# A change to a kernel

A Trainium2 kernel in Tile for eight cores. Each change is traced through the code before it is run; then its result is given, and at the end why.

## The inputs

From the reference program:

~~~python
kernel_name = 'mk_macaron_d1_jaxref_r8_ecfd3b'
~~~

The reference program's inputs, by name, type and shape, before any split over the cores:

~~~text
L0_attn_x: bfloat16 [8, 256, 128]
L0_attn_Wq: bfloat16 [512, 128]
L0_attn_Wk: bfloat16 [512, 128]
L0_attn_Wv: bfloat16 [1024, 128]
L0_attn_Wg: bfloat16 [1024, 128]
L0_attn_Wo: bfloat16 [128, 1024]
L0_attn_gn_weight: bfloat16 [1024]
L0_attn_gn_bias: bfloat16 [1024]
L0_ffn_ln1_g: bfloat16 [128]
L0_ffn_ln1_b: bfloat16 [128]
L0_ffn_w_qkv: bfloat16 [128, 384]
L0_ffn_b_qkv: bfloat16 [384]
L0_ffn_w_o: bfloat16 [128, 128]
L0_ffn_b_o: bfloat16 [128]
L0_ffn_ln2_g: bfloat16 [128]
L0_ffn_ln2_b: bfloat16 [128]
L0_ffn_gate_w: bfloat16 [128, 8]
L0_ffn_gate_b: bfloat16 [8]
L0_ffn_W1: bfloat16 [8, 128, 512]
L0_ffn_b1: bfloat16 [8, 512]
L0_ffn_W2: bfloat16 [8, 512, 128]
L0_ffn_b2: bfloat16 [8, 128]
~~~

## The kernel

This version passes the check below.

~~~python
from types import SimpleNamespace
import numpy as np
import ml_dtypes
import concourse.bass as bass
import concourse.tile as tile
from concourse import mybir
F32 = mybir.dt.float32
BF = mybir.dt.bfloat16
I32 = mybir.dt.int32
AF = mybir.ActivationFunctionType
ALU = mybir.AluOpType
AX = mybir.AxisListType
EPS = 1e-5
LIMIT = 60.0
SC = 8.0 ** -0.5
CF = 0.25
KB = 1.0 / (128.0 * CF)
MESH = ("core_a", "core_b", "hbm")
def input_shard_spec():
    return {"L0_attn_x": (MESH, None, None)}
def _tables():
    p = np.arange(128)
    t = np.arange(256, dtype=np.float64)
    inv = 1.0 / 10000.0 ** ((p % 32) * 2 / 64.0)
    ang = t[None, :] * inv[:, None]
    sgn = np.where(p % 64 < 32, -1.0, 1.0)[:, None]
    tab = np.zeros((128, 4, 2, 2, 256))
    for ot in range(4):
        h = ot * 2 + p // 64
        s = np.log2(1.0 - 2.0 ** (-5.0 - h))
        gq = 2.0 ** (t[None, :] * s[:, None]) / 8.0
        gk = 2.0 ** (-t[None, :] * s[:, None])
        tab[:, ot, 0, 0] = np.cos(ang) * gq
        tab[:, ot, 0, 1] = np.sin(ang) * gq * sgn
        tab[:, ot, 1, 0] = np.cos(ang) * gk
        tab[:, ot, 1, 1] = np.sin(ang) * gk * sgn
    return tab.reshape(128, -1).astype(np.float32).astype(ml_dtypes.bfloat16)
def kernel(tc, ins, outs):
    nc = tc.nc
    out = outs[0]
    I = {k.replace("L0_", ""): v for k, v in ins.items()}
    with tc.sbuf_pool(name="w", bufs=1) as W, tc.sbuf_pool(name="act", bufs=1) as P, \
            tc.sbuf_pool(name="rot", bufs=3) as R2, tc.sbuf_pool(name="hid", bufs=5) as RH, \
            tc.psum_pool(name="pa", bufs=2) as PA, tc.psum_pool(name="pb", bufs=4) as PB:
        cnt = [0]
        def pa(dt=F32):
            cnt[0] += 1
            return PA.tile([128, 1024], dt, tag="A", name=f"pa{cnt[0]}")
        def pb(dt=F32, n=512):
            cnt[0] += 1
            return PB.tile([128, n], dt, tag="B", name=f"pb{cnt[0]}")
        def sb(shape, dt, name):
            cnt[0] += 1
            return P.tile(shape, dt, name=f"{name}_{cnt[0]}")
        def wt(shape, dt, name):
            return W.tile(shape, dt, name=name)
        with tc.manual_schedule():
            body(nc, tc, I, W, R2, RH, pa, pb, sb, wt)
            x3 = body.x3
            every = W.tile([128, 8, 2, 128], BF, name="every")
            with tc.collective(replica_groups=[list(range(8))], shared_outs=[every[:]], sems=2) as cc:
                for a in range(2):
                    cc.remote_dma_broadcast_einops(every[:, :, a, :], x3[:, 128 * a:128 * a + 128],
                                                   remote_sem=cc.sems[a], repeat="R p f -> S p R f")
                for a in range(2):
                    cc.wait_inc(cc.sems[a], 16, acquire=[every[:, :, a, :]])
        nc.sync.dma_start(out=out[:, :, :].rearrange("r (p a) d -> p r a d", a=2), in_=every[:])
def body(nc, tc, I, W, R2, RH, pa, pb, sb, wt):
    V, S, G, T = nc.vector, nc.scalar, nc.gpsimd, nc.tensor
    with tc.manual_schedule():
        S.preload_act_table_set("natural_log_exp_and_others")
        tab_d = nc.inline_tensor(_tables(), name="tab_d")
        x0 = wt([128, 2, 128], BF, "x0")
        vb = wt([128, 8], BF, "vb")
        vg = wt([8, 2, 128], BF, "vg")
        wqkv = wt([128, 384], BF, "wqkv")
        w1 = wt([128, 8, 512], BF, "w1")
        w2 = wt([128, 8, 4, 128], BF, "w2")
        b1b = wt([128, 8, 512], BF, "b1b")
        woTf = wt([128, 128], BF, "woTf")
        wo_f = wt([128, 128], BF, "wo_f")
        gw_b = wt([128, 8], BF, "gw_b")
        gb_bc = wt([128, 8], BF, "gb_bc")
        b2r = wt([8, 128], BF, "b2r")
        nv = wt([128, 8, 128], BF, "nv")
        wqT = wt([128, 2, 2, 512], BF, "wqT")
        wgT = wt([128, 1024], BF, "wgT")
        tab = wt([128, 4, 2, 2, 256], BF, "tab")
        woT = wt([128, 8, 128], BF, "woT")
        def ld(dst, src):
            nc.sync.dma_start(out=dst, in_=src)
        def ldv(c0, name, n=1):
            nc.sync.dma_start(out=vb[:, c0:c0 + n], in_=I[name].rearrange("(c p) -> p c", p=128),
                              allow_slow_non_contiguous=True)
        def ldt(dst, name):
            nc.sync.dma_start_transpose(out=dst, in_=I[name][:, :])
        def ldw1(e, n):
            e = slice(e, e + n)
            nc.sync.dma_start(out=w1[:, e], in_=I["ffn_W1"][e].rearrange("e d f -> d e f"))
        def ldw2(e, n):
            e = slice(e, e + n)
            nc.sync.dma_start(out=w2[:, e], in_=I["ffn_W2"][e].rearrange("e (p j) d -> p e j d", j=4))
        def ldb1(e, n):
            nc.sync.dma_start(out=b1b[:, e:e + n, :].rearrange("p e f -> p (e f)"),
                              in_=I["ffn_b1"][e:e + n].rearrange("e f -> (e f)").rearrange("(o n) -> o n", o=1)
                              .to_broadcast([128, 512 * n]))
        def ldgb():
            nc.sync.dma_start(out=gb_bc[:],
                              in_=I["ffn_gate_b"].rearrange("(o d) -> o d", o=1).to_broadcast([128, 8]))
        def ldtab(ot):
            nc.sync.dma_start(out=tab[:, ot].rearrange("p b c t -> p (b c t)"), in_=tab_d[:, 1024 * ot:1024 * ot + 1024])
        ones = wt([128, 128], BF, "ones")
        m16 = wt([128, 16], BF, "m16")
        ident = wt([128, 128], BF, "ident")
        epsc = wt([128, 2], F32, "epsc")
        warm = wt([128, 512], BF, "warm")
        M4 = wt([128, 4, 128], BF, "M4")
        m4 = wt([128, 4], BF, "m4")
        cen = wt([128, 128], BF, "cen")
        identf = wt([128, 128], F32, "identf")
        cmask = wt([128, 128], BF, "cmask")
        sel = wt([128, 8, 128], BF, "sel")
        ebig = wt([128, 8, 128], BF, "ebig")
        v9s = [wt([128, 2, 16, 9], BF, f"v9_{i}") for i in range(2)]
        safes = [wt([128, 2, 128], BF, f"safe{i}") for i in range(2)]
        V.memset(ones[:], 1.0)
        def c_m16():
            G.affine_select(out=m16[:], in_=ones[:, 0:16], pattern=[[-8, 16]], compare_op=ALU.is_ge, fill=0.0, base=0,
                            channel_multiplier=1)
            G.affine_select(out=m16[:], in_=m16[:], pattern=[[8, 16]], compare_op=ALU.is_ge, fill=0.0, base=7,
                            channel_multiplier=-1)
        def c_id():
            G.affine_select(out=ident[:], in_=ones[:], pattern=[[-1, 128]], compare_op=ALU.is_equal, fill=0.0, base=0,
                            channel_multiplier=1)
        def c_eps():
            V.memset(epsc[:, 0:1], EPS)
            V.memset(epsc[:, 1:2], EPS * EPS)
        def c_warm():
            V.memset(warm[:], 0.0)
        def c_M4():
            V.tensor_reduce(out=m4[:], in_=m16[:].rearrange("p (g j) -> p j g", j=4), axis=AX.X, op=ALU.max)
            V.tensor_copy(M4[:], m4[:].unsqueeze(2).to_broadcast([128, 4, 128]))
        def heat(n):
            if n:
                wp = pb()
                T.matmul(wp[:], lhsT=warm[:, 0:128], rhs=warm[:], start=True, stop=True)
        vc = wt([128, 7], F32, "vc")
        def col(i):
            return vc[:, i:i + 1]
        def c_vb():
            V.tensor_copy(vc[:, 0:5], vb[:, 0:5])
        def c_v9(n):
            G.memset(v9s[n][:], 1.0)
        def c_idf():
            G.tensor_copy(identf[:], ident[:])
        def c_cen():
            G.tensor_scalar_add(cen[:], ident[:], -1.0 / 128)
        def c_lc():
            G.tensor_copy(vc[:, 5:7], vb[:, 5:7])
            G.tensor_scalar_mul(bkb[:], vb[:, 6:7], KB)
            G.tensor_scalar(LC[:], cen[:], col(5), bkb[:], ALU.mult, ALU.add)
        def c_cb(i):
            c = (4, 6, 7)[i]
            G.tensor_copy(cb_[:, i, :], vb[:, c:c + 1].to_broadcast([128, 128]))
        def c_safe(n):
            G.memset(safes[n][:], 0.0)
        def c_gwg():
            G.tensor_scalar_mul(gwg[:], gw_b[:], col(5))
        def c_ebig():
            G.memset(ebig[:], 0.0)
            G.memset(ebig[:].rearrange("p h c -> p (h c)")[:, 0:1024:129], 1.0 / 128)
        def c_sel():
            G.affine_select(out=sel[:], in_=ones[:].unsqueeze(1).to_broadcast([128, 8, 128]),
                            pattern=[[-1, 8], [0, 128]], compare_op=ALU.is_equal, fill=0.0, base=0,
                            channel_multiplier=1)
        def c_cmask():
            G.affine_select(out=cmask[:], in_=ones[:], pattern=[[1, 128]], compare_op=ALU.is_ge, fill=0.0, base=0,
                            channel_multiplier=-1)
        def copy(eng, dst, src, bias=None):
            if eng is S:
                S.copy(dst, src) if bias is None else S.activation(dst, src, AF.Identity, bias=bias)
            else:
                eng.tensor_copy(dst, src) if bias is None else eng.tensor_scalar_add(dst, src, bias)
        w1a = wt([128, 8, 512], BF, "w1a")
        LC = wt([128, 128], BF, "LC")
        bkb = wt([128, 1], F32, "bkb")
        gwg = wt([128, 8], F32, "gwg")
        bobs = wt([128, 264], F32, "bobs")
        bobc, bob, gbb = bobs[:, 0:128], bobs[:, 128:256], bobs[:, 256:264]
        woc = wt([128, 128], BF, "woc")
        cb_ = wt([128, 3, 128], BF, "colb")
        pp = {}
        def w1m(e):
            pp["w1", e] = ps = pb()
            T.matmul(ps[:], lhsT=LC[:], rhs=w1[:, e, :], start=True, stop=True)
        def w1e(e):
            V.scalar_tensor_tensor(w1a[:, e, :], b1b[:, e, :], KB, pp["w1", e][:], ALU.mult, ALU.add)
        def wocm():
            pp["woc"] = ps = pb()
            T.matmul(ps[:, 0:128], lhsT=woTf[:], rhs=cen[:], start=True, stop=True)
        def woce(eng):
            copy(eng, woc[:], pp["woc"][:, 0:128])
        def smallm():
            pp["small"] = ps = pb()
            T.matmul(ps[:, 0:128], lhsT=cb_[:, 0, :], rhs=woc[:], start=True, stop=False)
            T.matmul(ps[:, 0:128], lhsT=cb_[:, 2, :], rhs=cen[:], start=False, stop=True)
            T.matmul(ps[:, 128:256], lhsT=cb_[:, 0, :], rhs=wo_f[:], start=True, stop=False)
            T.matmul(ps[:, 128:256], lhsT=cb_[:, 2, :], rhs=ident[:], start=False, stop=True)
            T.matmul(ps[:, 256:264], lhsT=cb_[:, 1, :], rhs=gw_b[:], start=True, stop=False)
            T.matmul(ps[:, 256:264], lhsT=ident[:], rhs=gb_bc[:], start=False, stop=True)
        def smalle(eng):
            copy(eng, bobs[:], pp["small"][:, 0:264])
        wvT = wt([128, 8, 128], BF, "wvT")
        wow = wt([128, 8, 128], BF, "wow")
        wob = wt([128, 8, 128], BF, "wob")
        gnc = wt([128, 2, 8], F32, "gnc")
        def rotw(w, s, eng):
            o = wqT[:, w, 0, :].rearrange("p (b s i) -> p b s i", s=2, i=32)
            r = wqT[:, w, 1, :].rearrange("p (b s i) -> p b s i", s=2, i=32)
            copy(eng, r[:, :, s, :], o[:, :, 1 - s, :])
        def wvm(half):
            pp["wv", half] = ps = pb()
            for h in range(4):
                T.matmul(ps[:, 128 * h:128 * h + 128], lhsT=nv[:, 4 * half + h, :], rhs=cen[:], start=True, stop=True)
        def wve(half, eng):
            copy(eng, wvT[:, 4 * half:4 * half + 4, :].rearrange("p a b -> p (a b)"), pp["wv", half][:])
        def gnm():
            pp["gn"] = ps = pb(BF, 1024)
            for i in range(2):
                T.transpose(ps[:, 8 * i:8 * i + 8], vg[:, i, :], ident[0:8, 0:8])
        def gne(eng):
            copy(eng, gnc[:].rearrange("p a b -> p (a b)"), pp["gn"][:, 0:16])
        def wosc(i, k, eng):
            hs = slice(4 * k, 4 * k + 4)
            dst = (wow, wob)[i]
            eng.tensor_tensor(out=dst[:, hs], in0=woT[:, hs],
                              in1=gnc[:, i, hs].unsqueeze(2).to_broadcast([128, 4, 128]), op=ALU.mult)
        def stats(xt, mv, a):
            st = sb([128, 6], F32, "st")
            V.bn_stats(out=st[:], in_=xt[:, a, :])
            V.bn_aggr(out=mv[:, a, :], in_=st[:])
        def rstd(dst, src, scale=1.0, bias=None):
            l = sb([128, src.shape[-1]], F32, "l")
            S.activation(l[:], src, AF.Ln, bias=epsc[:, 0:1] if bias is None else bias, scale=scale)
            S.activation(dst, l[:], AF.Exp, scale=-0.5)
        shared = {"PT": sb([128, 2, 2, 16, 128], BF, "PT"), "q4": sb([128, 2, 4, 128], BF, "q4")}
        def ffn(xin, n, last):
            q_ = lambda a: slice(128 * a, 128 * a + 128)
            mv = sb([128, 2, 2], F32, "mv")
            r2 = sb([128, 2], F32, "r2")
            r1 = sb([128, 2], F32, "r1")
            h = sb([128, 2, 128], BF, "h")
            hT = sb([128, 256], BF, "hT")
            hp, qp = {}, {}
            qs = sb([128, 256], BF, "qs")
            kT = sb([128, 256], BF, "kT")
            q4 = shared["q4"]
            xp = sb([128, 2, 128], F32, "xp")
            v9 = v9s[n]
            def st(a):
                stats(xin, mv, a)
            def rl2(a):
                rstd(r2[:, a:a + 1], mv[:, a, 1:2], 1.0 + EPS, epsc[:, 1:2])
            def rl1():
                rstd(r1[:], mv[:, :, 1])
            def hn(a):
                V.tensor_scalar(h[:, a, :], xin[:, a, :], mv[:, a, 0:1], r2[:, a:a + 1], ALU.subtract, ALU.mult)
            def ht(a):
                hp[a] = pb(BF, 1024)
                T.transpose(hp[a][:, 0:128], h[:, a, :], ident[:])
            def hte(a, eng):
                if eng is S:
                    S.activation(hT[:, q_(a)], hp[a][:, 0:128], AF.Identity, bias=col(1), scale=col(0))
                else:
                    V.tensor_scalar(hT[:, q_(a)], hp[a][:, 0:128], col(0), col(1), ALU.mult, ALU.add)
            def mask_q(a, eng):
                eng.tensor_tensor(out=q4[:, a], in0=M4[:], in1=qs[:, q_(a)].unsqueeze(1).to_broadcast([128, 4, 128]),
                                  op=ALU.mult)
            def qm(a):
                qp[a] = pb()
                T.matmul(qp[a][:, 0:128], lhsT=wqkv[:, 0:128], rhs=hT[:, q_(a)], start=True, stop=True)
            def km(a):
                if a == 0:
                    qp["k"] = pa()
                T.matmul(qp["k"][:, 512 * a:512 * a + 128], lhsT=wqkv[:, 128:256], rhs=hT[:, q_(a)], start=True,
                         stop=True)
            def vm(a):
                if a == 0:
                    qp["v"] = pa()
                T.matmul(qp["v"][:, 512 * a:512 * a + 128], lhsT=hT[:, q_(a)], rhs=wqkv[:, 256:384], start=True,
                         stop=True)
            def xpv(a, eng):
                eng.tensor_scalar(xp[:, a, :], xin[:, a, :], mv[:, a, 0:1], r1[:, a:a + 1], ALU.subtract, ALU.mult)
            def qe(a, eng):
                copy(eng, qs[:, q_(a)], qp[a][:, 0:128], col(2))
            def ke(a, eng):
                copy(eng, kT[:, q_(a)], qp["k"][:, 512 * a:512 * a + 128])
            def ve(a, eng):
                copy(eng, v9[:, a, :, 0:8], qp["v"][:, 512 * a:512 * a + 128].rearrange("p (h d) -> p h d", d=8))
            PT = shared["PT"]
            on = sb([128, 2, 128], BF, "on")
            safe = safes[n]
            fl = sb([128, 1], I32, "fl")
            xpc = sb([128, 2, 128], F32, "xpc")
            bx = sb([128, 2, 128], F32, "bx")
            sps = {}
            def sc(c):
                a, hg, kt = c // 4, (c // 2) % 2, c % 2
                sps[c] = sp = pa()
                for i in range(2):
                    g = 2 * hg + i
                    ps = slice(32 * g, 32 * g + 32)
                    T.matmul(sp[:, 512 * i:512 * i + 512], lhsT=kT[ps, q_(kt)],
                             rhs=q4[ps, a].rearrange("p h q -> p (h q)"), start=True, stop=True)
            def ex(c):
                a, hg, kt = c // 4, (c // 2) % 2, c % 2
                S.activation(PT[:, kt, a, 8 * hg:8 * hg + 8, :].rearrange("p h q -> p (h q)"), sps[c][:], AF.Exp,
                             scale=SC)
            avs = {}
            def av(a, hg):
                if hg == 0:
                    avs[a] = pb()
                v = avs[a][:, 0:144].rearrange("p (h c) -> p h c", c=9)
                for i in range(8 * hg, 8 * hg + 8):
                    for kt in range(2):
                        T.matmul(v[:, i, :], lhsT=PT[:, kt, a, i, :], rhs=v9[:, kt, i, :], start=(kt == 0),
                                 stop=(kt == 1))
            def avn(a, hg):
                v = avs[a][:, 0:144].rearrange("p (h c) -> p h c", c=9)
                hs = slice(8 * hg, 8 * hg + 8)
                rc = sb([128, 8], F32, "rcf")
                V.reciprocal(rc[:], v[:, hs, 8])
                V.tensor_tensor(out=on[:, a, 64 * hg:64 * hg + 64].rearrange("p (h c) -> p h c", c=8),
                                in0=v[:, hs, 0:8], in1=rc[:].unsqueeze(2).to_broadcast([128, 8, 8]), op=ALU.mult)
            def select(a, hs):
                V.copy_predicated(on[:, a, hs], fl[:, 0:1].to_broadcast([128, hs.stop - hs.start]), safe[:, a, hs])
            bd = {}
            def bound1():
                aq = sb([128, 2], F32, "aq")
                V.tensor_reduce(out=aq[:, 0:1], in_=qs[:], axis=AX.X, op=ALU.max, apply_absolute_value=True)
                V.tensor_reduce(out=aq[:, 1:2], in_=kT[:], axis=AX.X, op=ALU.max, apply_absolute_value=True)
                bd["pr"] = sb([128, 128], BF, "pr")
                V.tensor_scalar(bd["pr"][:], ones[:], aq[:, 0:1], aq[:, 1:2], ALU.mult, ALU.mult)
            def bound2m():
                bd["bp"] = bp = pb()
                T.matmul(bp[:, 0:16], lhsT=bd["pr"][:], rhs=m16[:], start=True, stop=True)
            def bound2e():
                bm = sb([128, 1], F32, "bm")
                V.tensor_reduce(out=bm[:], in_=bd["bp"][:, 0:16], axis=AX.X, op=ALU.max)
                V.tensor_scalar(fl[:], bm[:], LIMIT / SC, None, ALU.is_gt)
            def fallback():
                rv = nc.values_load(fl[0:1, 0:1], min_val=0, max_val=1)
                with tc.If(rv != 0):
                    with tc.For_i(0, 16) as hd:
                        sp = pb()
                        tp = pb(BF, 1024)
                        km = R2.tile([128, 256], BF, name="km")
                        V.tensor_tensor(out=km[:], in0=kT[:], in1=m16[:, bass.ds(hd, 1)].to_broadcast([128, 256]),
                                        op=ALU.mult)
                        for a in range(2):
                            T.matmul(sp[:, 0:256], lhsT=qs[:, q_(a)], rhs=km[:], start=True, stop=True)
                            nm = R2.tile([128, 1], F32, name="nm")
                            V.tensor_reduce(out=nm[:], in_=sp[:, 0:256], axis=AX.X, op=ALU.max, negate=True)
                            V.tensor_scalar_mul(nm[:], nm[:], SC)
                            pe = R2.tile([128, 256], BF, name="pe")
                            S.activation(pe[:], sp[:, 0:256], AF.Exp, bias=nm[:], scale=SC)
                            for kt in range(2):
                                T.transpose(tp[:, q_(kt)], pe[:, q_(kt)], ident[:])
                            pt = R2.tile([128, 256], BF, name="pts")
                            V.tensor_copy(pt[:], tp[:, 0:256])
                            avp = sp[:, 256:265]
                            for kt in range(2):
                                T.matmul(avp, lhsT=pt[:, q_(kt)],
                                         rhs=v9[:, kt, bass.ds(hd, 1), :].rearrange("p h c -> p (h c)"),
                                         start=(kt == 0), stop=(kt == 1))
                            rc = R2.tile([128, 1], F32, name="rc")
                            V.reciprocal(rc[:], sp[:, 264:265])
                            V.tensor_scalar_mul(safe[:, a, bass.ds(hd * 8, 8)], sp[:, 256:264], rc[:])
            oT = sb([128, 256], BF, "oT")
            yT, hf, hb = {}, {}, {}
            ops = {}
            def o_T(a):
                ops[a] = pb(BF, 1024)
                T.transpose(ops[a][:, 0:128], on[:, a, :], ident[:])
            def o_e(a, eng):
                copy(eng, oT[:, q_(a)], ops[a][:, 0:128])
            def xpc_(a, eng):
                eng.tensor_tensor(out=xpc[:, a, :], in0=xp[:, a, :], in1=bobc, op=ALU.add)
            def bx_(eng):
                eng.tensor_tensor(out=bx[:], in0=xp[:], in1=bob.unsqueeze(1).to_broadcast([128, 2, 128]), op=ALU.add)
                eng.tensor_scalar_mul(bx[:], bx[:], 0.5)
                eng.tensor_tensor(out=bx[:], in0=bx[:], in1=xin[:], op=ALU.add)
            def y_0(a):
                yT[a] = pb()
                T.matmul(yT[a][:, 0:128], lhsT=xpc[:, a, :], rhs=identf[:], start=True, stop=False)
            def y_T(a):
                T.matmul(yT[a][:, 0:128], lhsT=woc[:], rhs=oT[:, q_(a)], start=False, stop=True)
            sy, ys = {}, {}
            def sq(a, eng):
                sy[a] = sb([128, 128], BF, "sqy")
                if eng is S:
                    S.activation(sy[a][:], yT[a][:, 0:128], AF.Square)
                else:
                    ys[a] = sb([128, 128], F32, "ys")
                    V.tensor_copy(ys[a][:], yT[a][:, 0:128])
                    V.tensor_tensor(out=sy[a][:], in0=ys[a][:], in1=ys[a][:], op=ALU.mult)
            def sumsq(a):
                T.matmul(yT[a][:, 128:256], lhsT=ones[:], rhs=sy[a][:], start=True, stop=True)
            rb = {}
            def rs(a):
                rb[a] = sb([128, 128], F32, "rb")
                rstd(rb[a][:], yT[a][:, 128:256], 1.0 / 128)
            def hfe(a):
                hf[a] = sb([128, 128], F32, "hf")
                V.tensor_tensor(out=hf[a][:], in0=yT[a][:, 0:128], in1=rb[a][:], op=ALU.mult)
            def hbe(a, eng):
                hb[a] = sb([128, 128], BF, "hb")
                copy(eng, hb[a][:], hf[a][:], CF)
            lp, ew, acc = {}, {}, sb([128, 2, 128], F32, "acc")
            def gate_mm(a):
                lp[a] = pb()
                T.matmul(lp[a][:, 256:264], lhsT=hf[a][:], rhs=gwg[:], start=True, stop=True)
            gt, ge = {}, {}
            def gate1(a):
                gt[a] = sb([128, 16], F32, "lg")
                V.tensor_tensor(out=gt[a][:, 0:8], in0=lp[a][:, 256:264], in1=gbb, op=ALU.add)
                V.max(out=gt[a][:, 8:16], in_=gt[a][:, 0:8])
                ge[a] = sb([128, 10], F32, "eg")
                V.tensor_scalar(ge[a][:], gt[a][:, 0:10], gt[a][:, 8:9], None, ALU.subtract)
            def gexp(a):
                S.activation(ge[a][:], ge[a][:], AF.Exp)
            def gate2(a):
                em = sb([128, 8], F32, "em")
                V.scalar_tensor_tensor(em[:], gt[a][:, 0:8], gt[a][:, 9:10], ge[a][:, 0:8], ALU.is_ge, ALU.mult)
                den = sb([128, 1], F32, "den")
                V.tensor_scalar(den[:], ge[a][:, 9:10], 2.0, 2.0, ALU.mult, ALU.add)
                rd = sb([128, 1], F32, "rd")
                V.reciprocal(rd[:], den[:])
                ew[a] = sb([128, 8], F32, "ew")
                V.tensor_scalar_mul(ew[a][:], em[:], rd[:])
            ewT = {}
            def base1(a):
                T.transpose(lp[a][0:8, 128:256], ew[a][:], identf[:])
            def base1e(a, eng):
                ewT[a] = sb([8, 128], BF, "ewT")
                if eng is S:
                    S.mul(ewT[a][:], lp[a][0:8, 128:256], 2.0)
                else:
                    eng.tensor_scalar_mul(ewT[a][:], lp[a][0:8, 128:256], 2.0)
            def base2(a):
                T.matmul(lp[a][:, 0:128], lhsT=oT[:, q_(a)], rhs=wo_f[:], start=True, stop=False)
                T.matmul(lp[a][:, 0:128], lhsT=ewT[a][:], rhs=b2r[:], start=False, stop=True)
            def base2e(a):
                V.scalar_tensor_tensor(acc[:, a, :], lp[a][:, 0:128], 0.5, bx[:, a, :], ALU.mult, ALU.add)
            up, hid, dn = {}, {}, {}
            def up_(a, u):
                up[a, u] = p = pa()
                for i in range(2):
                    for j in range(4):
                        T.matmul(p[:, 512 * i + 128 * j:512 * i + 128 * j + 128],
                                 lhsT=w1a[:, 2 * u + i, :].rearrange("p (c j) -> p j c", j=4)[:, j, :], rhs=hb[a][:],
                                 start=True, stop=True)
                hid[a, u] = RH.tile([128, 2, 512], BF, name="hid")
            def act(a, u, split):
                hflat = hid[a, u][:].rearrange("p e f -> p (e f)")
                if split:
                    S.activation(hid[a, u][:, 0, :], up[a, u][:, 0:512], AF.Relu)
                    V.tensor_scalar_max(hid[a, u][:, 1, :], up[a, u][:, 512:1024], 0.0)
                else:
                    S.activation(hflat, up[a, u][:], AF.Relu)
            def dn_(a, u):
                dn[a, u] = p = pb()
                for i in range(2):
                    for j in range(4):
                        T.matmul(p[:, q_(i)], lhsT=hid[a, u][:, i, 128 * j:128 * j + 128], rhs=w2[:, 2 * u + i, j, :],
                                 start=(j == 0), stop=(j == 3))
            res = acc if not last else wt([128, 256], BF, "mine")
            def comb(a, e):
                dst = acc[:, a, :]
                if last and e == 7:
                    dst = res[:, q_(a)]
                V.scalar_tensor_tensor(dst, dn[a, e // 2][:, q_(e % 2)], ew[a][:, e:e + 1], acc[:, a, :], ALU.mult,
                                       ALU.add)
            return SimpleNamespace(**locals())
        def retention(x1):
            h = sb([128, 2, 128], BF, "rh")
            hT = sb([128, 256], BF, "rhT")
            mv = sb([128, 2, 2], F32, "rmv")
            rr = sb([128, 2], F32, "rrr")
            qk = sb([128, 4, 2, 256], BF, "qk")
            vt = sb([128, 2, 8, 128], BF, "vt")
            sg = sb([128, 8, 256], BF, "sg")
            ST = sb([128, 8, 3, 128], BF, "ST")
            sqo = sb([128, 8, 256], BF, "sqo")
            og = sb([128, 8, 256], BF, "og")
            u = sb([128, 8, 256], BF, "u")
            x2 = sb([128, 2, 128], F32, "x2")
            hp = {}
            def st(a):
                stats(x1, mv, a)
            def ln(a):
                rstd(rr[:, a:a + 1], mv[:, a, 1:2])
            def hn(a):
                V.tensor_scalar(h[:, a, :], x1[:, a, :], mv[:, a, 0:1], rr[:, a:a + 1], ALU.subtract, ALU.mult)
            def ht(a):
                hp[a] = pb(BF, 1024)
                T.transpose(hp[a][:, 0:128], h[:, a, :], ident[:])
            def hte(a, eng):
                copy(eng, hT[:, a:256:2], hp[a][:, 0:128])
            tmps, rps, sps = {}, {}, {}
            def rotm(ot, w):
                rps[ot, w] = ps = pb()
                for c in range(2):
                    T.matmul(ps[:, 256 * c:256 * c + 256], lhsT=wqT[:, w, c, 128 * ot:128 * ot + 128], rhs=hT[:],
                             start=True, stop=True)
            def rotv(ot, w):
                if ot not in tmps:
                    tmps[ot] = sb([128, 2, 2, 256], BF, "rtmp")
                V.tensor_tensor(out=tmps[ot][:, w], in0=rps[ot, w][:].rearrange("p (c t) -> p c t", c=2),
                                in1=tab[:, ot, w], op=ALU.mult)
            def rota(ot, w, eng):
                eng.tensor_tensor(out=qk[:, ot, w], in0=tmps[ot][:, w, 0, :], in1=tmps[ot][:, w, 1, :], op=ALU.add)
            gps, vps = {}, {}
            def gm(i):
                gps[i] = ps = pb()
                for k in range(2):
                    T.matmul(ps[:, 256 * k:256 * k + 256], lhsT=wgT[:, 256 * i + 128 * k:256 * i + 128 * k + 128],
                             rhs=hT[:], start=True, stop=True)
            def ge(i):
                S.activation(sg[:, 2 * i:2 * i + 2, :].rearrange("p a t -> p (a t)"), gps[i][:], AF.Silu)
            def vm(c, a):
                vps[c, a] = ps = pb()
                T.matmul(ps[:], lhsT=hT[:, 128 * a:128 * a + 128],
                         rhs=wvT[:, 4 * c:4 * c + 4, :].rearrange("p a b -> p (a b)"), start=True, stop=True)
            def ve(c, a, eng):
                copy(eng, vt[:, a, 4 * c:4 * c + 4, :].rearrange("p a b -> p (a b)"), vps[c, a][:])
            def score(ot):
                ps = pa()
                for i in range(2):
                    rs_ = slice(64 * i, 64 * i + 64)
                    T.matmul(ps[:, 512 * i:512 * i + 256], lhsT=qk[rs_, ot, 1, 0:128], rhs=qk[rs_, ot, 0, :],
                             start=True, stop=True)
                for i in range(2):
                    rs_ = slice(64 * i, 64 * i + 64)
                    T.matmul(ps[:, 512 * i + 256:512 * i + 384], lhsT=qk[rs_, ot, 1, 128:256],
                             rhs=qk[rs_, ot, 0, 128:256], start=True, stop=True)
                sps[ot] = ps[:].rearrange("p (h b t) -> p h b t", h=2, b=4)
            def mask(ot, eng):
                dst = ST[:, 2 * ot:2 * ot + 2, 0:3:2, :]
                if eng is V:
                    V.tensor_tensor(out=dst, in0=sps[ot][:, :, 0:3:2, :],
                                    in1=cmask[:].unsqueeze(1).unsqueeze(1).to_broadcast([128, 2, 2, 128]), op=ALU.mult)
                else:
                    S.copy(dst, sps[ot][:, :, 0:3:2, :])
                    for i in range(2):
                        G.affine_select(out=ST[:, 2 * ot + i, 0:3:2, :], in_=ST[:, 2 * ot + i, 0:3:2, :],
                                        pattern=[[0, 2], [1, 128]], compare_op=ALU.is_ge, fill=0.0, base=0,
                                        channel_multiplier=-1)
            def offd(ot, eng):
                copy(eng, ST[:, 2 * ot:2 * ot + 2, 1, :], sps[ot][:, :, 1, :])
            ops = {}
            def outp(ot):
                ps = pb()
                for i in range(2):
                    hd = 2 * ot + i
                    T.matmul(ps[:, 256 * i:256 * i + 256], lhsT=vt[:, 0, hd, :],
                             rhs=ST[:, hd, 0:2, :].rearrange("p a t -> p (a t)"), start=True, stop=True)
                    T.matmul(ps[:, 256 * i + 128:256 * i + 256], lhsT=vt[:, 1, hd, :], rhs=ST[:, hd, 2, :],
                             start=False, stop=True, skip_group_check=True)
                ops[ot] = ps
            def square(ot):
                ps = ops[ot]
                S.activation(sqo[:, 2 * ot:2 * ot + 2, :].rearrange("p a t -> p (a t)"), ps[:], AF.Square)
            def ogm(ot):
                ps = ops[ot]
                V.tensor_tensor(out=og[:, 2 * ot:2 * ot + 2, :].rearrange("p a t -> p (a t)"), in0=ps[:],
                                in1=sg[:, 2 * ot:2 * ot + 2, :].rearrange("p a t -> p (a t)"), op=ALU.mult)
            pvs, r8s, prs = {}, {}, {}
            def var(half, k):
                if k == 0:
                    pvs[half] = pb()
                for hd in (4 * half + 2 * k, 4 * half + 2 * k + 1):
                    T.matmul(pvs[half][:, 0:256], lhsT=ebig[:, hd, :], rhs=sqo[:, hd, :], start=(hd == 4 * half),
                             stop=(hd == 4 * half + 3))
            def rnorm(half):
                lv = sb([128, 256], F32, "lv")
                S.activation(lv[:], pvs[half][:, 0:256], AF.Ln, bias=epsc[:, 0:1])
                r8s[half] = r8 = sb([128, 256], BF, "r8")
                S.activation(r8[:], lv[:], AF.Exp, scale=-0.5)
            def bcast(half):
                prs[half] = pr = pa()
                for k in range(4):
                    T.matmul(pr[:, 256 * k:256 * k + 256], lhsT=sel[:, 4 * half + k, :], rhs=r8s[half][:], start=True,
                             stop=True)
            def unorm(half, k):
                pr = prs[half]
                hs = slice(4 * half + 2 * k, 4 * half + 2 * k + 2)
                V.tensor_tensor(out=u[:, hs, :].rearrange("p a t -> p (a t)"),
                                in0=og[:, hs, :].rearrange("p a t -> p (a t)"),
                                in1=pr[:, 512 * k:512 * k + 512], op=ALU.mult)
            yp = [None, None]
            def proj(a, bias, q):
                fst = yp[a] is None
                if fst:
                    yp[a] = pb()
                srcs, wts = (sg, wob) if bias else (u, wow)
                for hd in (2 * q, 2 * q + 1):
                    T.matmul(yp[a][:, 0:128], lhsT=srcs[:, hd, a:256:2], rhs=wts[:, hd, :], start=fst,
                             stop=not bias and hd == 7)
                    fst = False
            def fin(a):
                V.tensor_add(x2[:, a, :], yp[a][:, 0:128], x1[:, a, :])
            return SimpleNamespace(**locals())
        A = ffn(x0, 0, False)
        R = retention(A.acc)
        B = ffn(R.x2, 1, True)
        body.x3 = B.res
        c_warm()
        heat(1)
        c_id()
        c_idf()
        c_eps()
        ld(x0[:], I["attn_x"][0].rearrange("(p a) d -> p a d", a=2))
        c_cen()
        c_m16()
        A.st(0)
        A.rl2(0)
        c_M4()
        A.hn(0)
        heat(1)
        A.ht(0)
        heat(1)
        heat(1)
        heat(1)
        ldv(0, "ffn_ln1_g")
        ldv(6, "ffn_ln2_b")
        ldv(2, "ffn_b_qkv", 3)
        ld(wqkv[:], I["ffn_w_qkv"][:, :])
        ldv(5, "ffn_ln2_g")
        ldv(7, "ffn_b_o")
        ldv(1, "ffn_ln1_b")
        ldw1(0, 4)
        ld(wo_f[:], I["ffn_w_o"][:, :])
        ldgb()
        ldb1(0, 4)
        ldt(woTf[:], "ffn_w_o")
        ldw1(6, 2)
        ldt(wqT[:, 0, 0, :], "attn_Wq")
        ld(nv[:], I["attn_Wv"].rearrange("(a p) i -> p a i", p=128))
        ld(gw_b[:], I["ffn_gate_w"][:, :])
        ldw2(0, 4)
        ldw1(4, 2)
        ldb1(4, 2)
        ldt(wgT[:], "attn_Wg")
        ld(vg[:, 1, :], I["attn_gn_bias"].rearrange("(a b) -> a b", b=128))
        ldb1(6, 2)
        ldtab(0)
        ldt(woT[:], "attn_Wo")
        ld(vg[:, 0, :], I["attn_gn_weight"].rearrange("(a b) -> a b", b=128))
        ldtab(2)
        ldw2(4, 4)
        ld(b2r[:], I["ffn_b2"][:, :])
        ldtab(3)
        ldt(wqT[:, 1, 0, :], "attn_Wk")
        ldtab(1)
        c_cb(0)
        c_cb(2)
        c_lc()
        c_safe(0)
        c_v9(0)
        A.st(1)
        A.rl2(1)
        A.rl1()
        A.hn(1)
        A.ht(1)
        heat(1)
        c_vb()
        A.hte(0, V)
        A.hte(1, S)
        A.km(0)
        A.qm(0)
        A.qm(1)
        A.vm(0)
        heat(1)
        A.km(1)
        A.vm(1)
        A.xpv(1, V)
        A.qe(1, S)
        A.ke(0, S)
        A.ve(1, S)
        A.ke(1, S)
        A.ve(0, S)
        A.mask_q(1, G)
        c_cb(1)
        A.qe(0, V)
        A.xpv(0, V)
        A.mask_q(0, V)
        A.bound1()
        heat(1)
        A.sc(0)
        A.ex(0)
        A.sc(1)
        heat(1)
        w1m(1)
        A.ex(1)
        heat(1)
        w1m(0)
        A.sc(2)
        wocm()
        woce(V)
        A.ex(2)
        heat(1)
        w1e(0)
        w1e(1)
        A.sc(3)
        A.ex(3)
        A.av(0, 0)
        A.sc(4)
        A.avn(0, 0)
        A.ex(4)
        smallm()
        A.bound2m()
        heat(1)
        smalle(V)
        A.sc(5)
        A.av(0, 1)
        A.sc(6)
        heat(1)
        A.ex(5)
        A.avn(0, 1)
        A.bound2e()
        A.fallback()
        A.select(0, slice(0, 128))
        A.xpc_(0, G)
        A.bx_(G)
        c_gwg()
        A.xpc_(1, G)
        rotw(1, 1, G)
        c_v9(1)
        A.sc(7)
        A.o_T(0)
        A.o_e(0, V)
        heat(1)
        A.y_0(0)
        A.y_T(0)
        A.sq(0, V)
        w1m(3)
        w1m(4)
        A.sumsq(0)
        w1e(3)
        A.ex(6)
        A.ex(7)
        A.rs(0)
        A.hfe(0)
        A.hbe(0, V)
        A.av(1, 0)
        A.avn(1, 0)
        A.select(1, slice(0, 64))
        A.y_0(1)
        w1m(2)
        w1e(4)
        A.up_(0, 0)
        A.av(1, 1)
        heat(1)
        A.avn(1, 1)
        A.select(1, slice(64, 128))
        w1e(2)
        A.o_T(1)
        A.gate_mm(0)
        A.gate1(0)
        A.gexp(0)
        A.act(0, 0, 0)
        w1m(5)
        w1m(7)
        A.o_e(1, V)
        A.y_T(1)
        A.up_(0, 1)
        A.act(0, 1, 0)
        w1e(5)
        A.gate2(0)
        A.sq(1, V)
        w1m(6)
        A.up_(0, 2)
        A.sumsq(1)
        A.base1(0)
        A.rs(1)
        A.base1e(0, S)
        A.act(0, 2, 0)
        A.dn_(0, 1)
        w1e(6)
        w1e(7)
        A.up_(0, 3)
        A.dn_(0, 0)
        A.hfe(1)
        A.base2(0)
        A.base2e(0)
        A.gate_mm(1)
        A.gate1(1)
        A.hbe(1, V)
        A.comb(0, 0)
        A.comb(0, 1)
        A.act(0, 3, 0)
        A.gexp(1)
        A.dn_(0, 3)
        A.up_(1, 0)
        A.act(1, 0, 0)
        A.dn_(0, 2)
        A.comb(0, 2)
        A.gate2(1)
        A.comb(0, 3)
        A.comb(0, 4)
        A.up_(1, 1)
        A.base1(1)
        A.act(1, 1, 0)
        A.base1e(1, V)
        A.comb(0, 5)
        A.dn_(1, 0)
        A.up_(1, 2)
        A.base2(1)
        gnm()
        A.act(1, 2, 0)
        A.up_(1, 3)
        A.dn_(1, 1)
        gne(S)
        A.comb(0, 6)
        A.comb(0, 7)
        A.base2e(1)
        rotw(0, 0, G)
        c_sel()
        wosc(1, 0, G)
        wosc(1, 1, G)
        c_safe(1)
        c_ebig()
        rotw(0, 1, G)
        wosc(0, 0, G)
        c_cmask()
        wosc(0, 1, G)
        A.comb(1, 0)
        A.comb(1, 1)
        A.comb(1, 2)
        A.comb(1, 3)
        R.st(0)
        A.act(1, 3, 0)
        R.ln(0)
        A.dn_(1, 2)
        A.comb(1, 4)
        A.comb(1, 5)
        R.hn(0)
        wvm(1)
        A.dn_(1, 3)
        rotw(1, 0, V)
        A.comb(1, 6)
        A.comb(1, 7)
        R.st(1)
        heat(1)
        heat(1)
        R.ln(1)
        wve(1, V)
        R.hn(1)
        R.ht(0)
        wvm(0)
        heat(1)
        R.hte(0, V)
        heat(1)
        heat(1)
        R.ht(1)
        R.hte(1, S)
        heat(1)
        R.rotm(0, 1)
        R.gm(2)
        wve(0, S)
        S.preload_act_table_set("silu_and_others")
        R.rotm(0, 0)
        R.ge(2)
        R.rotv(0, 1)
        R.rotv(0, 0)
        R.rota(0, 0, G)
        R.rota(0, 1, V)
        R.rotm(1, 1)
        R.gm(0)
        R.ge(0)
        R.rotm(1, 0)
        R.rotm(2, 0)
        R.gm(1)
        R.ge(1)
        R.vm(0, 0)
        R.score(0)
        R.ve(0, 0, S)
        R.rotv(1, 1)
        R.rotv(1, 0)
        R.rota(1, 1, G)
        R.rota(1, 0, G)
        R.gm(3)
        R.vm(0, 1)
        R.ge(3)
        R.ve(0, 1, S)
        R.rotv(2, 0)
        R.mask(0, V)
        R.offd(0, V)
        R.rota(2, 0, V)
        S.preload_act_table_set("natural_log_exp_and_others")
        R.rotm(2, 1)
        R.rotv(2, 1)
        R.rota(2, 1, G)
        R.vm(1, 0)
        R.rotm(3, 1)
        R.score(1)
        R.vm(1, 1)
        R.ve(1, 0, S)
        R.rotv(3, 1)
        R.mask(1, V)
        R.offd(1, S)
        R.rotm(3, 0)
        R.score(2)
        R.offd(2, V)
        R.rotv(3, 0)
        R.rota(3, 0, G)
        R.outp(0)
        R.square(0)
        R.ve(1, 1, S)
        R.outp(1)
        R.mask(2, V)
        R.ogm(0)
        R.rota(3, 1, V)
        R.var(0, 0)
        R.outp(2)
        R.square(1)
        R.var(0, 1)
        R.rnorm(0)
        R.score(3)
        R.mask(3, V)
        R.ogm(1)
        R.proj(0, 1, 0)
        R.proj(0, 1, 1)
        R.bcast(0)
        R.offd(3, S)
        R.square(2)
        R.outp(3)
        R.square(3)
        R.var(1, 0)
        R.var(1, 1)
        R.rnorm(1)
        R.proj(0, 1, 2)
        R.proj(1, 1, 0)
        R.proj(1, 1, 1)
        R.proj(0, 1, 3)
        R.unorm(0, 0)
        R.unorm(0, 1)
        R.bcast(1)
        R.ogm(3)
        R.ogm(2)
        R.proj(0, 0, 0)
        R.proj(0, 0, 1)
        R.unorm(1, 0)
        R.proj(0, 0, 2)
        R.proj(1, 1, 2)
        R.proj(1, 1, 3)
        R.proj(1, 0, 0)
        R.proj(1, 0, 1)
        R.unorm(1, 1)
        R.proj(0, 0, 3)
        R.proj(1, 0, 2)
        R.proj(1, 0, 3)
        R.fin(0)
        R.fin(1)
        heat(1)
        heat(1)
        heat(1)
        B.st(0)
        B.rl2(0)
        B.st(1)
        B.rl2(1)
        B.rl1()
        B.hn(0)
        B.ht(0)
        B.hn(1)
        B.ht(1)
        B.hte(0, V)
        B.xpv(0, G)
        B.hte(1, V)
        heat(1)
        B.qm(0)
        B.km(0)
        heat(1)
        B.qm(1)
        B.km(1)
        heat(1)
        B.vm(0)
        B.vm(1)
        B.ke(1, S)
        B.ke(0, S)
        B.ve(1, S)
        B.ve(0, S)
        B.qe(1, S)
        B.mask_q(1, G)
        B.qe(0, V)
        B.mask_q(0, V)
        B.sc(0)
        B.ex(0)
        B.sc(1)
        B.ex(1)
        B.xpc_(0, V)
        B.bound1()
        heat(1)
        B.sc(2)
        B.ex(2)
        B.bound2m()
        B.sc(3)
        B.av(0, 0)
        B.avn(0, 0)
        B.ex(3)
        B.sc(4)
        B.bound2e()
        B.fallback()
        B.av(0, 1)
        B.avn(0, 1)
        B.select(0, slice(0, 128))
        B.ex(4)
        B.sc(6)
        B.sc(5)
        B.ex(6)
        B.ex(5)
        B.o_T(0)
        B.y_0(0)
        B.o_e(0, V)
        B.y_T(0)
        heat(1)
        B.sq(0, V)
        B.sumsq(0)
        B.rs(0)
        B.av(1, 0)
        B.avn(1, 0)
        B.hfe(0)
        B.hbe(0, V)
        heat(1)
        B.sc(7)
        B.ex(7)
        B.gate_mm(0)
        B.up_(0, 0)
        B.gate1(0)
        B.gexp(0)
        B.act(0, 0, 0)
        B.av(1, 1)
        B.up_(0, 1)
        B.act(0, 1, 0)
        B.xpv(1, V)
        B.xpc_(1, V)
        B.avn(1, 1)
        B.select(1, slice(64, 128))
        B.select(1, slice(0, 64))
        B.bx_(G)
        B.y_0(1)
        B.o_T(1)
        B.o_e(1, V)
        B.up_(0, 2)
        B.y_T(1)
        B.gate2(0)
        B.dn_(0, 0)
        B.act(0, 2, 0)
        B.sq(1, V)
        B.base1(0)
        B.sumsq(1)
        B.base1e(0, V)
        B.rs(1)
        B.hfe(1)
        B.hbe(1, V)
        B.up_(0, 3)
        B.base2(0)
        B.dn_(0, 1)
        B.act(0, 3, 0)
        B.gate_mm(1)
        B.up_(1, 0)
        B.act(1, 0, 0)
        B.base2e(0)
        B.comb(0, 0)
        B.comb(0, 1)
        B.gate1(1)
        B.comb(0, 2)
        B.gexp(1)
        B.gate2(1)
        B.comb(0, 3)
        B.up_(1, 3)
        B.dn_(0, 3)
        B.up_(1, 1)
        B.dn_(0, 2)
        B.act(1, 1, 0)
        B.act(1, 3, 0)
        B.base1(1)
        B.base1e(1, V)
        B.comb(0, 4)
        B.comb(0, 5)
        B.dn_(1, 0)
        B.base2(1)
        B.base2e(1)
        B.comb(0, 6)
        B.comb(1, 0)
        B.up_(1, 2)
        B.act(1, 2, 0)
        B.dn_(1, 1)
        B.dn_(1, 3)
        B.dn_(1, 2)
        B.comb(0, 7)
        heat(1)
        B.comb(1, 1)
        B.comb(1, 2)
        B.comb(1, 3)
        B.comb(1, 4)
        B.comb(1, 5)
        B.comb(1, 6)
        B.comb(1, 7)
        heat(1)
        heat(1)
~~~

## The check

Each version is built for the chip and then run in the instruction-level simulator with its race detector on. The run must end, and the outputs must be finite and agree with the reference within bounds. A version can fail by a data race, a semaphore race, a deadlock, NaN or inf, wrong values, a read of memory that it has not written, or a refusal by the build. The simulator fills memory that was never written with NaN and refuses most reads of bytes that still belong to an earlier tile. Tile gives a tile its slot at its first write; tiles of one tag take their slots in the order in which the code first writes them, while other ready work may be reordered; a deadlock over slots is found when the kernel is built.

## Change 1, to the kernel above

~~~diff
--- before.py
+++ after.py
@@ -10,6 +10,7 @@
 AF = mybir.ActivationFunctionType
 ALU = mybir.AluOpType
 AX = mybir.AxisListType
+ET = mybir.EngineType
 EPS = 1e-5
 LIMIT = 60.0
 SC = 8.0 ** -0.5
@@ -349,13 +350,13 @@
                 V.tensor_reduce(out=bm[:], in_=bd["bp"][:, 0:16], axis=AX.X, op=ALU.max)
                 V.tensor_scalar(fl[:], bm[:], LIMIT / SC, None, ALU.is_gt)
             def fallback():
-                rv = nc.values_load(fl[0:1, 0:1], min_val=0, max_val=1)
+                rv = nc.values_load(fl[0:1, 0:1], engines=(ET.Activation, ET.PE, ET.DVE), min_val=0, max_val=1)
                 with tc.If(rv != 0):
-                    with tc.For_i(0, 16) as hd:
-                        sp = pb()
-                        tp = pb(BF, 1024)
+                    sp = pb()
+                    tp = pb(BF, 1024)
+                    for hd in range(16):
                         km = R2.tile([128, 256], BF, name="km")
-                        V.tensor_tensor(out=km[:], in0=kT[:], in1=m16[:, bass.ds(hd, 1)].to_broadcast([128, 256]),
+                        V.tensor_tensor(out=km[:], in0=kT[:], in1=m16[:, hd:hd + 1].to_broadcast([128, 256]),
                                         op=ALU.mult)
                         for a in range(2):
                             T.matmul(sp[:, 0:256], lhsT=qs[:, q_(a)], rhs=km[:], start=True, stop=True)
@@ -371,11 +372,11 @@
                             avp = sp[:, 256:265]
                             for kt in range(2):
                                 T.matmul(avp, lhsT=pt[:, q_(kt)],
-                                         rhs=v9[:, kt, bass.ds(hd, 1), :].rearrange("p h c -> p (h c)"),
+                                         rhs=v9[:, kt, hd, :],
                                          start=(kt == 0), stop=(kt == 1))
                             rc = R2.tile([128, 1], F32, name="rc")
                             V.reciprocal(rc[:], sp[:, 264:265])
-                            V.tensor_scalar_mul(safe[:, a, bass.ds(hd * 8, 8)], sp[:, 256:264], rc[:])
+                            V.tensor_scalar_mul(safe[:, a, 8 * hd:8 * hd + 8], sp[:, 256:264], rc[:])
             oT = sb([128, 256], BF, "oT")
             yT, hf, hb = {}, {}, {}
             ops = {}
~~~

### Trace

1. The diff, hunk by hunk.
 - Hunk 1 adds `ET = mybir.EngineType`. No buffer is touched.
 - Hunk 2 gives `values_load` `engines=(ET.Activation, ET.PE, ET.DVE)`. It replaces `tc.For_i(0, 16)` by a Python `range(16)`, and moves `sp` and `tp` (tag B, 4 slots) from the loop body to the `If` body. `m16` is now sliced `hd:hd + 1`.
 - Hunk 3 indexes `v9[:, kt, hd, :]` and `safe[:, a, 8 * hd:8 * hd + 8]` with Python integers.

2. New names. `mybir` is imported, and `ET` is read only in `fallback`. The names Activation, PE and DVE are the chip's internal names for ScalarE, TensorE and VectorE. Whether `mybir.EngineType` spells its members so, and whether `values_load` takes an `engines` keyword, is not in the printed lines. Nothing printed contradicts either.

3. Does any instruction inside the `If` sit on an engine without the value? The body line by line:
 - `V.tensor_tensor` (km): DVE.
 - `T.matmul` (sp): PE.
 - `V.tensor_reduce` and `V.tensor_scalar_mul` (nm): DVE.
 - `S.activation` (pe): Activation.
 - `T.transpose`: PE.
 - `V.tensor_copy` (pt): DVE.
 - `T.matmul` (avp): PE.
 - `V.reciprocal` and `V.tensor_scalar_mul`: DVE.

 No `G.` and no `nc.sync` call occurs. The three listed engines are exactly the three used.

4. Could the old `For_i` have forced all five engines, and could leaving it behind drop a needed wait? The dynamic loop's back edge was an all-engine barrier with a semaphore reset. With `range(16)` there is no back edge, so no reset needs Pool or SP. The orders that barrier gave must now come from tile dependencies. Cross-engine inputs of the block:
 - `kT` and `qs`, written by S or V in `ke` and `qe`.
 - `m16`, written by G in `c_m16`.
 - `v9`, written by G in `c_v9` and by S in `ve`.
 - `safe`, written by G in `c_safe`.
 - `ident`, written by G.

 All are ordinary tiles, whose RAW and WAW edges Tile records and turns into semaphores, whether or not Pool itself branches. No hand-written wait is present or removed.

5. Does Pool or SP need to know that the block ran? After `A.fallback()` the consumer of `safe` is `select`, a `V.copy_predicated`, which is on DVE and follows the `If` there. The next Pool work is `A.xpc_(0, G)`, reading `xp` and `bobc`, neither written in the block. `c_v9(1)` writes `v9s[1]`, while A's block reads `v9s[0]`. `c_safe(1)` writes `safes[1]`, while A's block writes `safes[0]`. B's block uses `safes[1]` and `v9s[1]`, written by Pool long before it in code order. So Pool has no conflicting access with the conditional code after it. How Tile balances semaphore counts on the not-taken path is not shown in the printed lines.

6. Tag B slots for A. Four slots of one bank each go with `pa`'s 2 × 4 KiB = 4 banks, giving 8 banks in all. Tiles of tag B before `A.fallback()` with their last readers, besides those of `ht` and `qm`, which `hte` and `qe` read earlier:
 - `w1m(0)` and `w1m(1)`: read by `w1e(0)` and `w1e(1)`, earlier.
 - `wocm`: read by `woce(V)`, earlier.
 - `smallm`: read by `smalle(V)`, earlier.
 - `bound2m`: read in `bound2e`, just before.
 - `avs[0]`: read by `avn(0, 1)`, before `bound2e`.
 - heat tiles: no reader.

 All can be released before `sp` and `tp` are written. Two slots are needed, four can come free, and no later instruction is needed to free one.

7. Tag B slots for B. `B.av(0, 0)` and `avn(0, 0)` precede `B.fallback()`, but `av(0, 1)` and `avn(0, 1)` follow it, so `avs[0]` stays live. `bp` has its last reader in `bound2e`. At the block: `avs[0]` + `sp` + `tp` = 3 of 4 slots. No cycle arises. Hoisting the two tiles keeps two slots for the whole block instead of two per trip, so the peak is unchanged.

8. Reuse of one `sp` and `tp` across heads. Trip `hd` = 0, `a` = 0:
 - the matmul writes `sp[:, 0:256]`;
 - V and S read it;
 - the transposes write `tp[:, 0:128]` and `tp[:, 128:256]`, and V copies `tp[:, 0:256]`;
 - two matmuls write `sp[:, 256:265]`, `start` on `kt` = 0 and accumulation on `kt` = 1;
 - V reads columns 264 and 256:264.

 At `a` = 1, and at `hd` = 1, the next `start=True` matmul overwrites `sp[:, 0:256]`; its WAR on the S and V reads is tracked on the same tile. Does the `first_mm` of the 0:256 matmul disturb an open group in 256:265? The Trainium skill's PSUM page states that it clears the bank's bits, not its data. The pair at 256:265 is complete by then, and its own `start` falls between the score matmul and `kt` = 1, so nothing partial is lost. Trip 15 ends identically.

9. PSUM collisions. PE writes and V or S reads share the bank of `sp`. Tile serializes same-bank pairs of different engines within a tensor, and `sp` and `tp` are separate one-bank tiles: 256 + 9 fp32 columns against 512, and 1024 bf16 = 2 KiB. S's Exp and V's reduce both read `sp`, but `nm` is a bias of the Exp, so they are ordered by data as well.

10. Rotating tiles `km`, `nm`, `pe`, `pts`, `rc`: 3 slots each, each tag written 16 or 32 times. At `hd` = 3 the fourth `km` waits for the matmuls of `hd` = 0, which precede it. At most one of each needs to be live, and no tile of these tags is live outside the block, so there is no deadlock. The tags and sizes are unchanged, so space does not grow.

11. Shapes. `m16[:, hd:hd + 1]` is [128, 1], broadcast to [128, 256], in range up to column 15. `v9[:, kt, hd, :]` is [128, 9] against `avp` [128, 9]. `8 * hd:8 * hd + 8` reaches 120:128 of `safe`'s 128. All match what `bass.ds` addressed, `hd * 8` included.

12. First read of `safe` when the branch is not taken: `c_safe` has memset it, and `select` is predicated on `fl`. Values are unaffected. `fl` is written by DVE in `bound2e`; each of the three loading engines must wait for it, and `fl[0:1, 0:1]` is a tile access that Tile orders, as it was for the full set.

13. Weighing. No race, starvation or wrong index emerges. The riskiest access is the conditional write `safe[:, a, 8 * hd:8 * hd + 8]` by a block Pool no longer enters; it closes because `safe` is an ordinary tile, and Tile orders its only later reader, `V.copy_predicated`, behind the write. What remains is whether the builder accepts an `If` over a subset of engines. The forecast is that the version passes, with a build refusal or a semaphore complaint as the leftover risk.

Verdict before the run: it passes the check (chance of passing: 77 in 100).

### Result

The version passed the check.

## Why change 1 passed

A near version deadlocked:

~~~text
concourse.bass_interp.DeadlockException: Deadlock detected!
Tile pb259_1688 (needed by I-1687, BassTileConditionalBlock from kernel.py::354) is waiting for a slot of tag 'B' of pool 'pb' (bufs=4); only 1 of that tag's slots is held (by pb255_1648), but this control-flow block can't start until as many are free as its body uses.
If the tiles on a line above must be live at the same time, raise bufs= for their tag or give some of them another tag.
Core 0, ins I-2232, InstMatmult from kernel.py::327 deadlocked waiting for instruction I-1687, BassTileConditionalBlock from kernel.py::354 to start in instruction I-2232
[cut]
~~~

From that version to this one:

~~~diff
--- before.py
+++ after.py
@@ -353,7 +353,7 @@
                 rv = nc.values_load(fl[0:1, 0:1], engines=(ET.Activation, ET.PE, ET.DVE), min_val=0, max_val=1)
                 with tc.If(rv != 0):
+                    sp = pb()
+                    tp = pb(BF, 1024)
                     for hd in range(16):
-                        sp = pb()
-                        tp = pb(BF, 1024)
                         km = R2.tile([128, 256], BF, name="km")
                         V.tensor_tensor(out=km[:], in0=kT[:], in1=m16[:, hd:hd + 1].to_broadcast([128, 256]),
~~~

The change could most easily have broken over tag `B`, which has four slots (`bufs=4`). In layer B, `B.av(0, 0)` comes before `B.fallback()` and `B.av(0, 1)` after it. Both write `avs[0]`, so that tile holds a slot across the `If`. The last reader of `bp` is in `bound2e`, so three slots can be free. The body allocates `sp` and `tp` once each, because both `pb` calls stand above `for hd in range(16):`, and two fits in three.

The deciding rule comes from the message: "this control-flow block can't start until as many are free as its body uses". In the near version the two `pb` calls sat inside the unrolled loop, giving 16 × 2 = 32 tiles of tag `B`. One slot was held, by pb255_1648, and the block I-1687 could not start. I-2232, a matmul, was waiting for that block. The holder is layer B's `avs[0]`: from `B.av(0, 0)` to the block, `cnt` counts `avs[0]`, `rcf`, the tile of `B.sc(4)`, `bm` and then the block's first `sp`, which matches the step from pb255 to pb259. Line 327 is the `T.matmul` in `av`, so the waiting matmul is in `av(0, 1)`, which must run before `avs[0]` can be released.

Whether the requirement is 32 or capped at four is not printed, but either exceeds three. In the earlier kernel `tc.For_i(0, 16)` protected the same two calls: one traced body, two tiles.

Reuse across heads stays sound, since each trip's rewrites of `sp` and `tp` are ordered behind the earlier reads by Tile.

On a chip. No chip run of this version is shown, and a pass in the simulator leaves that open.

The trace in hindsight. The forecast was right. Step 7 decided it: in layer B `avs[0]` stays live across the block, and with `sp` and `tp` that makes 3 of 4 slots; the recount agrees. Step 6 holds for layer A, where `av(0, 1)` and `avn(0, 1)` precede the block. Step 10 argues by ordinary rotation of the 3-slot `R2` tags; no tile of those tags is live outside the block. Step 2 rested on a guess about `ET` and the `engines` keyword, and step 13 left open an `If` over three engines; the pass settles that both build. Step 5 left open the semaphore balance when the branch is not taken; the simulator found no fault there. Whether the check's inputs ever take the branch is not shown.

To carry over. When a dynamic loop inside a Tile `If` is unrolled in Python, count, for each tag with a tile that stays live across the block, every tile of that tag the unrolled body writes, and compare it with the slots left free.
